# A change to a kernel

A Trainium2 kernel in raw Bass. Each change is traced through the code before it is run; then its result is given, and at the end why.

## The inputs

From the reference program:

~~~python
kernel_name = 'mk_gnn_resnorm_d4_gnn_r16_100e24'
~~~

The reference program's inputs, by name, type and shape:

~~~text
x: float32 [6250, 160]
src: int32 [100000]
dst: int32 [100000]
edge_attr_16: float32 [100000, 16]
edge_attr_3: float32 [100000, 3]
edge_attr_4: float32 [100000, 4]
edge_attr_64: float32 [100000, 64]
edge_attr_8: float32 [100000, 8]
node_vec1: float32 [6250, 1]
L0_gnn_ln1_w0: float32 [64]
L0_gnn_ln1_b0: float32 [64]
L0_gnn_ln1_w1: float32 [32]
L0_gnn_ln2_w0: float32 [64]
L0_gnn_ln2_b0: float32 [64]
L0_gnn_ln2_w1: float32 [32]
L0_gnn_msrc_ws: float32 [64, 64]
L0_gnn_msrc_wv: float32 [32, 32]
L0_gnn_mdst_ws: float32 [64, 64]
L0_gnn_mdst_bs: float32 [64]
L0_gnn_mdst_wv: float32 [32, 32]
L0_gnn_rw1: float32 [64, 64]
L0_gnn_rb1: float32 [64]
L0_gnn_rg1: float32 [64]
L0_gnn_rbe1: float32 [64]
L0_gnn_rw2: float32 [64, 64]
L0_gnn_rb2: float32 [64]
L0_gnn_rg2: float32 [64]
L0_gnn_rbe2: float32 [64]
L0_gnn_rw3: float32 [64, 224]
L0_gnn_roff: float32 [224]
L0_gnn_lin_ws: float32 [96, 128]
L0_gnn_lin_bs: float32 [128]
L0_gnn_lin_wv: float32 [128, 32]
L0_gnn_alpha_dot: float32 [8, 8]
L0_gnn_proj_ws: float32 [64, 64]
L0_gnn_proj_bs: float32 [64]
L0_gnn_proj_wv: float32 [32, 32]
L0_gnn_f1_ws: float32 [64, 192]
L0_gnn_f1_bs: float32 [192]
L0_gnn_f1_wv: float32 [32, 64]
L0_gnn_f2_ws: float32 [128, 64]
L0_gnn_f2_bs: float32 [64]
L0_gnn_f2_wv: float32 [64, 32]
L1_gnn_W_skip0: float32 [64, 96]
L1_gnn_W_skip1: float32 [32, 32]
L1_gnn_W_nl0: float32 [64, 64]
L1_gnn_W_nl1: float32 [32, 32]
L1_gnn_W_fc1: float32 [64, 64]
L1_gnn_W_fc2: float32 [64, 224]
L1_gnn_W_out_s: float32 [96, 96]
L1_gnn_W_out_v: float32 [128, 32]
L2_gnn_gamma_s: float32 [64]
L2_gnn_beta_s: float32 [64]
L2_gnn_gamma_v: float32 [32]
L2_gnn_Ws_src: float32 [64, 64]
L2_gnn_Wv_src: float32 [32, 32]
L2_gnn_Ws_dst: float32 [64, 64]
L2_gnn_Wv_dst: float32 [32, 32]
L2_gnn_W_rbf: float32 [16, 224]
L2_gnn_W_alpha: float32 [96, 64]
L2_gnn_alpha_dot: float32 [1, 4, 16]
L2_gnn_Ws_val: float32 [96, 64]
L2_gnn_Wv_val: float32 [128, 32]
L2_gnn_Wg: float32 [64, 32]
L2_gnn_w2_ss: float32 [64]
L2_gnn_w2_sv: float32 [64]
L2_gnn_w2_vs: float32 [32]
L2_gnn_w2_vv0: float32 [32]
L2_gnn_w2_vv1: float32 [32]
L2_gnn_Ws_vlin: float32 [96, 64]
L2_gnn_Wv_vlin: float32 [128, 32]
L2_gnn_Wps: float32 [64, 64]
L2_gnn_Wpv: float32 [32, 32]
L3_gnn_W_sc_s: float32 [64, 64]
L3_gnn_W_sc_v: float32 [32, 32]
L3_gnn_W1_s: float32 [64, 64]
L3_gnn_W1_v: float32 [32, 32]
L3_gnn_W2_s: float32 [96, 64]
L3_gnn_W2_v: float32 [96, 32]
L3_gnn_W3: float32 [96, 1]
L3_gnn_fcW1: float32 [8, 64]
L3_gnn_fcW2: float32 [64, 192]
~~~

## The kernel

This version passes the check below. Parts that the changes do not touch are left out, as marked.

~~~python
from contextlib import ExitStack
import numpy as np
import concourse.bass as bass
from concourse import mybir
F32 = mybir.dt.float32
I32 = mybir.dt.int32
ALU = mybir.AluOpType
ACT = mybir.ActivationFunctionType
AX = mybir.AxisListType
P = 128
N_NODES, N_EDGES = 6250, 100000
C0, C1 = 64, 32
C1V = 3 * C1
CX = C0 + C1V
G = 4
PAIRS = -(-N_NODES // (P * 2 * G))
NT = PAIRS * 2 * G
ET = 784
NPAD, EPAD = P * NT, P * ET
TM = 4
# ... lines 21 to 27 stand in the diff
ER = 16
SUM_W = (168, None, 164, 384)
SQ3 = float(np.sqrt(np.float32(3.0)))
class Names:
# ... lines 32 to 34 left out
    def release(self):
        self.nc.clear_and_free_semaphores(list(self.sems.values()))
        self.nc.all_engine_barrier()
    def sb(self, name, shape, dt=F32):
        return self.ctx.enter_context(self.nc.sbuf_tensor(f"{self.tag}_{name}", shape, dt))
    def ps(self, name, shape):
        return self.ctx.enter_context(self.nc.psum_tensor(f"{self.tag}_{name}", shape, F32))
    def sem(self, name):
        if name not in self.sems:
            self.sems[name] = self.nc.alloc_semaphore(f"{self.tag}_{name}")
        return self.sems[name]
def wait(eng, sem, value):
    if not isinstance(value, int) or value > 0:
        eng.wait_ge(sem, value)
def wait_apart(eng, sem, value, passed):
    if not isinstance(value, int):
        eng.wait_ge(sem, value)
        eng.sem_inc(passed, 1)
    elif value > 0:
        eng.wait_ge(sem, value)
# ... lines 55 to 59 left out
        def i_of(skew, more=0):
            i = n - skew
            return (i, i % ring, i // ring) if 0 <= i < n_macros + more else None
        return i_of
    def looped(j, s):
        def i_of(skew, more=0):
            u = (s - skew) % ring
            part = (s - skew - u) // ring
            return (j + part) * ring + u, u, j + part
# ... lines 69 to 83 left out
def bcast(ap, axis, n):
    ap = ap.unsqueeze(axis)
    shape = list(ap.shape)
    shape[axis] = n
    return ap.to_broadcast(shape)
# ... lines 89 to 92 left out
def setup(nc, ctx, D):
    N = Names(nc, ctx, "w")
    W = {}
    loads = []
    def tile(name, shape, *parts, dt=F32):
        W[name] = N.sb(name, shape, dt)
        loads.extend((W[name], region, src) for region, src in parts)
    def whole(name, shape, src):
# ... lines 101 to 179 left out
    tile("l3_w2_s", [96, 65], ((slice(0, 96), slice(0, 64)), D["L3_gnn_W2_s"]), ((slice(0, 96), slice(64, 65)), D["L3_gnn_W3"]))
    whole("l3_w2_v", [96, 32], D["L3_gnn_W2_v"])
    cleared = [k for k in W if k not in ("x", "na", "ident", "tri", "spare", "half", "norm", "unsorted", "lane", "shift", "keep", "block", "last")]
    with ExitStack() as inner:
        L = Names(nc, inner, "setup")
        filled, loaded, shaped, wiped = L.sem("filled"), L.sem("loaded"), L.sem("shaped"), L.sem("wiped")
# ... lines 186 to 205 left out
        def _(dve):
# ... lines 207 to 236 left out
            def scale(k, rows, cols, by):
                t = W[k][rows, cols]
                link(nc.vector.tensor_scalar(t, t, by, None, ALU.mult))
            A = slice(None)
# ... lines 241 to 244 left out
            dve.sem_inc(L.sem("values"), 1)
# ... lines 246 to 250 left out
            scale("l2_adot", A, A, 0.8)
            scale("l2b_t0", slice(96, 128), slice(0, 32), float(np.sqrt(0.5)))
            scale("l2b_t1", slice(0, 64), slice(64, 128), float(np.sqrt(0.5)))
            scale("l2b_t0", A, slice(32, 128), W["l2_w2"][:, 0:1])
            scale("l2b_t1", A, slice(0, 64), W["l2_w2"][:, 1:2])
            scale("l2b_t1", A, slice(128, 160), W["l2_w2"][:, 1:2])
# ... lines 257 to 265 stand in the diff
            scale("l3_sc_s", A, A, 1.0 / 8)
            scale("l3_sc_v", A, A, 1.0 / float(np.sqrt(32.0)))
            scale("l3_w2_s", A, slice(0, 64), f)
            scale("l3_w2_s", A, slice(64, 65), 0.1 * f)
            scale("l3_w2_s", slice(64, 96), A, 1.0 / SQ3)
            scale("l3_w2_v", A, A, f)
# ... lines 272 to 276 left out
        def _(sp):
            sp.dma_start(W["x"][:, :, :], D["x"].rearrange("(t p) c -> p t c", p=P)).then_inc(loaded, 16)
            sp.dma_start(W["na"][:, :], D["node_vec1"].rearrange("a b -> (a b)").rearrange("(t p) -> p t", p=P), allow_slow_non_contiguous=True).then_inc(loaded, 16)
            sp.dma_start(dst[:, :], D["dst"]).then_inc(loaded, 16)
# ... lines 281 to 291 left out
            pe.wait_ge(L.sem("values"), 1)
# ... lines 293 to 301 left out
def edge_tables(nc, W, D):
    with ExitStack() as ctx:
        S = Names(nc, ctx, "tables")
        sem = S.sem
# ... lines 306 to 311 left out
        edges, at = S.sb("edges", [BOUNDS, 1]), S.sb("at", [BOUNDS, 1])
# ... lines 313 to 387 left out
        def _(dve):
            tt, ts, stt, copy = nc.vector.tensor_tensor, nc.vector.tensor_scalar, nc.vector.scalar_tensor_tensor, nc.vector.tensor_copy
# ... lines 390 to 424 left out
            dve.wait_ge(sem("turned"), 1)
# ... lines 426 to 428 left out
    at = lambda r, c: (slice(r, r + C1), slice(c, c + C1))
# ... lines 430 to 433 left out
    width = max(o + s.shape[1] for s, o in scalar) + more
# ... lines 435 to 442 left out
    width = flat.shape[1] // shares
# ... lines 444 to 451 left out
    loaded, scaled = S.sem("vec_loaded"), S.sem("dirs")
# ... lines 453 to 460 left out
def comp(ap, n=3):
    return ap.rearrange("p t (d c) -> p t d c", d=n)
def dirs_of(dirs, i, a, b):
    return bcast(dirs[:, bass.ds(i * TM, TM), a:b], 3, C1)
def dve_cross(nc, dve, i, O, tmp, Y, c0, X, u0, S, tag):
    first, second, done = S.sem(tag + "_first"), S.sem(tag + "_second"), S.sem(tag + "_done")
    wait(dve, done, i)
    T = lambda n, a, b: comp(tmp[:, n, :, C1 * a:C1 * b], b - a)
    tt = nc.vector.tensor_tensor
# ... lines 470 to 487 left out
    tt = nc.vector.tensor_tensor
# ... lines 489 to 504 left out
    tt(F[:, :, X_D:X_D + C1], psW[:, :, 160:192], dot[:, :, :], ALU.mult).then_inc(S.sem("products"), 1)
def pe_message_maps(nc, pe, i, k, FT, o, W, w, rows, S, tag, ahead):
# ... lines 507 to 512 left out
    nc.tensor.matmul(o[:, scalars + C1:scalars + P], f[:, 2 * P:3 * P], W[w + "_t2"][:, :], start=False, stop=True,
                     skip_group_check=True).then_inc(S.sem(tag + "_linear"), 1)
# ... lines 515 to 518 left out
def pe_turn(nc, pe, i, k, F, psF, ident, S, tag, ahead, groups=3):
    wait_apart(pe, S.sem(tag + "_FT"), i * TM + k + 1 - ahead, S.sem("pe_passed"))
    for g in range(groups):
        last = nc.tensor.transpose(psF[:, P * g:P * g + P], F[:, k, P * g:P * g + P], ident[:, :])
    last.then_inc(S.sem(tag + "_turned"), 1)
def pe_maps(nc, pe, i, k, FT, o, W, w, scalars, S, tag, ahead):
    first, second = scalars + C1, scalars + P
# ... lines 526 to 530 left out
    nc.tensor.matmul(o[:, second:second + C1V], f[0:96, 2 * P:3 * P], W[w + "_t2"][:, :], start=True, stop=True,
                     skip_group_check=True).then_inc(S.sem(tag + "_linear"), 1)
# ... lines 533 to 539 left out
def act_move(nc, act, i, k, FT, psF, S, tag, width=F_W):
# ... lines 541 to 563 left out
def scatter_tensors(S, width):
    return dict(krow=[S.sb(f"krow{u}", [P, TM, P], I32) for u in range(2)],
                kcol=[S.sb(f"kcol{u}", [P, TM], I32) for u in range(2)],
                same=[S.sb(f"same{u}", [P, TM, P]) for u in range(2)], early=S.sb("early", [P, TM, P]), count=S.sb("count", [P, TM]),
                away=S.sb("away", [P, TM]), row=[S.sb(f"row{u}", [P, TM], I32) for u in range(2)],
                sums=[S.sb(f"sums{u}", [P, TM, width]) for u in range(2)])
def sp_keys(sp, i, u, j, T, D, key, S):
    wait_apart(sp, S.sem("rows"), i - 1, S.sem("sp_passed"))
# ... lines 572 to 574 left out
def dve_rows(nc, dve, i, u, j, T, W, S):
    dve.wait_ge(S.sem(f"keys{u}"), (j + 1) * 32)
    wait(dve, S.sem("summed"), (i - 1) * TM)
    nc.vector.tensor_tensor(T["same"][u][:, :, :], T["krow"][u][:, :, :], bcast(T["kcol"][u][:, :], 2, P),
                            ALU.is_equal).then_inc(S.sem("same"), 1)
    dve.wait_ge(S.sem("same"), i + 1)
    wait(dve, S.sem("rows"), i)
    for k in range(TM):
        nc.vector.tensor_tensor_reduce(T["early"][:, k, :], T["same"][u][:, k, :], W["tri"][:, :], 1.0, 0.0, ALU.mult, ALU.add,
                                       T["count"][:, k:k + 1]).then_inc(S.sem("counted"), 1)
# ... lines 585 to 588 left out
    nc.vector.scalar_tensor_tensor(out=T["away"][:, :], in0=T["count"][:, :], scalar=1.0, in1=T["away"][:, :], op0=ALU.min,
                                   op1=ALU.mult).then_inc(S.sem("away"), 1)
    dve.wait_ge(S.sem("away"), 2 * i + 2)
# ... lines 592 to 610 stand in the diff
    for k in range(TM):
        wait_apart(pool, S.sem("sums"), i * TM + k + 1, passed)
        wait_apart(pool, S.sem(f"added{k}"), i * 16, passed)
        pool.indirect_dma_start(acc[k], bass.IndirectOffsetOnAxis(T["row"][u][:, k:k + 1], 0), T["sums"][u][:, k, :], None,
                                compute_op=ALU.add).then_inc(S.sem(f"added{k}"), 16)
def layer0_edges(nc, W, D, logits):
    LAG = 3
    WEIGHTS, PRODUCT, TURN, CROSS, LAST = *range(2 * LAG, 2 * LAG + 3), 2 * LAG + 4, 2 * LAG + 5
    RING = 4
    with ExitStack() as ctx:
        S = Names(nc, ctx, "e0")
        sem = S.sem
        dirs, sp_dirs, dve_dirs = load_directions(nc, S, D, W["norm"][0])
        pair = lambda name, shape: [S.sb(f"{name}{u}", shape) for u in range(2)]
# ... lines 625 to 637 left out
        xb, th = S.sb("xb", [P, TM, 64]), S.sb("th", [P, TM, 64])
        psH, psT = S.ps("psH", [P, 2 * TM, 64]), S.ps("psT", [P, 512])
# ... lines 640 to 692 left out
                    nc.scalar.activation(th[:, :, :], xb[:, :, :], ACT.Tanh, scale=0.5).then_inc(sem("th"), 1)
# ... lines 694 to 713 left out
        def _(pe):
            passed = sem("pe_passed")
            def body(i_of_ring):
                i_of = by_two(i_of_ring)
                def hidden():
# ... lines 719 to 721 left out
                    first, second = not isinstance(j, int) or j < NM, not isinstance(j, int) or j >= LAG
# ... lines 723 to 740 left out
                    wait_apart(pe, sem("products"), m[0] + 1, passed)
# ... lines 742 to 761 left out
                    wait_apart(pe, sem("products"), i, passed)
# ... lines 763 to 796 left out
                    wait(dve, sem("products"), i)
# ... lines 798 to 800 left out
                    dve.wait_ge(sem("th"), i + 1)
# ... lines 802 to 826 left out
def dve_products(nc, dve, i, psW, msg, msg0, prod, dot, F, r, S, ready, free, ready0=None):
    tt = nc.vector.tensor_tensor
# ... lines 829 to 843 left out
    tt(F[:, :, F_D:F_D + C1], psW[:, :, 160:192], dot[:, :, :], ALU.mult).then_inc(S.sem("products"), 1)
# ... lines 845 to 848 left out
    rows = D["y0_t"].rearrange("t p -> (t p)").rearrange("(c n) -> c n", c=8)
# ... lines 850 to 872 left out
def sorted_maxima(nc, W, D, logits, probs, H, tag, chunks=()):
    with ExitStack() as ctx:
        S = Names(nc, ctx, tag)
# ... lines 876 to 885 left out
        sem = S.sem
# ... lines 887 to 963 left out
        S = Names(nc, ctx, tag)
        sem = S.sem
# ... lines 966 to 969 left out
            before, total, away = S.sb("before", [P, TM]), S.sb("total", [P, TM]), S.sb("away", [P, TM])
# ... lines 971 to 976 left out
        moved = 3 * TM if first else 2 * TM
# ... lines 978 to 996 left out
                    wait_apart(sp, sem("moved"), i * 16 * moved, sem("sp_passed"))
# ... lines 998 to 1007 left out
                sp.wait_ge(sem("moved"), NM * 16 * moved)
# ... lines 1009 to 1043 left out
                            pool.indirect_dma_start(to, bass.IndirectOffsetOnAxis(place[:, k:k + 1], 0), src[:, k, :], None).then_inc(sem("moved"), 16)
# ... lines 1045 to 1104 left out
                    dve.wait_ge(sem("rows"), 16)
                    nc.vector.tensor_copy(targets[:, :], rows[:, :, 13].bitcast(I32)).then_inc(sem("targets"), 1)
def softmax_weights(nc, W, D, logits, probs, H, tag, scaled=()):
    with ExitStack() as ctx:
        S = Names(nc, ctx, tag)
        sem = S.sem
# ... lines 1111 to 1125 left out
        def _(dve):
# ... lines 1127 to 1135 left out
            for n_chunk, c in enumerate(chunks):
                x, n, whole = probs[:, c, :], logits[:, c, :], power[:, c, :]
# ... lines 1138 to 1164 left out
def attention_sums(nc, W, D, layer, H, tag):
    width = CX + H
    sums = D["sums"][layer]
    with ExitStack() as ctx:
        S = Names(nc, ctx, tag)
        sem = S.sem
        ring = lambda name, shape, n, dt=F32: [S.sb(f"{name}{u}", shape, dt) for u in range(n)]
        RING = 4
# ... lines 1173 to 1175 left out
        psS = [S.ps(f"psS{u}", [P, 512]) for u in range(RING)]
        values, weights = blocks_of(D["val"]), blocks_of(D["probs"][H])
# ... lines 1178 to 1210 left out
                    wait_apart(pool, sem("summed"), i - RING + 1, sem("pool_passed"))
# ... lines 1212 to 1223 left out
                    wait(dve, sem("summed"), i - RING + 1)
# ... lines 1225 to 1230 left out
                    dve.wait_ge(sem("summed"), i + 1)
# ... lines 1232 to 1239 left out
        def _(pe):
            passed = sem("pe_passed")
            def body(i_of):
                if m := i_of(SUM):
# ... lines 1244 to 1250 left out
                    last.then_inc(sem("summed"), 1)
            steps(pe, V, LAST, body, RING)
        @block.scalar
        def _(act):
            def body(i_of):
                if m := i_of(0):
# ... lines 1257 to 1260 left out
                    at = act.value_load(W["block"][0:1, bass.ds(i, 1)], min_val=0, max_val=NM - 1)
                    act.dma_start(key[u][:, :], block_at(targets, at)).then_inc(sem(f"in{u}"), 16)
# ... lines 1263 to 1275 stand in the diff
        h = [S.sb(f"h{u}", [64, ME]) for u in range(2)]
# ... lines 1277 to 1285 stand in the diff
        @block.sync
        def _(sp):
# ... lines 1288 to 1297 left out
        def _(pool):
            def body(i_of):
                if m := i_of(LAST):
                    pool_scatter(nc, pool, *m, T, acc, S)
                if m := i_of(0):
                    pool_gather(nc, pool, *m, ix, (D["tab_src"],), (g,), S, (sem("products"), m[0] - 1))
            steps(pool, NM, LAST, body)
            for k in range(TM):
                pool.wait_ge(sem(f"added{k}"), 16 * NM)
# ... lines 1307 to 1312 stand in the diff
                    wait_apart(pe, sem(f"es{u}"), (j + 1) * 16, passed)
                    wait_apart(pe, sem("h"), i, passed)
# ... lines 1315 to 1321 stand in the diff
                    wait_apart(pe, sem("products"), i - 1, passed)
# ... lines 1323 to 1328 stand in the diff
            def body(i_of):
                if m := i_of(0):
                    i, u, j = m
                    act.wait_ge(sem("pre"), i + 1)
# ... lines 1333 to 1342 stand in the diff
                if m := i_of(1):
                    i, u, j = m
                    psW = psWs[u]
                    dve.wait_ge(sem(f"gathered{u}"), (j + 1) * 16 * TM)
# ... lines 1347 to 1353 stand in the diff
                    tt(comp(xw[:, :, :]), bcast(psW[:, :, 192:224], 2, 3), v, ALU.mult)
                    dve.wait_ge(sem("prod"), i + 1)
                    nc.vector.tensor_reduce(dot[:, :, :], prod[:, :, :].rearrange("p t (d c) -> p t c d", d=3), AX.X, ALU.add)\
                        .then_inc(sem("dot"), 1)
                    wait(dve, sem("summed"), (i - 1) * TM)
                    tt(R[:, :, 0:C0], psW[:, :, 0:64], s, ALU.mult)
# ... lines 1360 to 1365 left out
                    X = lambda a, b: comp(xw[:, :, C1 * a:C1 * b], b - a)
# ... lines 1367 to 1373 left out
                    last.then_inc(sem("products"), 1)
                    dve_rows(nc, dve, i, u, j, T, W, S)
            steps(dve, NM, LAST, body)
def plain_convolution(nc, W, D, tag):
    GATHER, PRE, WEIGHTS, PRODUCT, SUM, TOTAL, STORE = 2, 3, 4, 5, 6, 7, 8
    TURN, LAST, RING, ROWS4 = GATHER, STORE, 8, 4
    width = SUM_W[3]
    sums = D["sums"][3]
    with ExitStack() as ctx:
        S = Names(nc, ctx, tag)
        sem = S.sem
# ... lines 1385 to 1389 left out
        rows, total = ring("rows", [P, TM, width], 2), ring("total", [P, width], RING)
        psE, psH = S.ps("psE", [ER * TM, 512]), S.ps("psH", [64, 512])
        psWs = [S.ps(f"psW{u}", [P, TM, 256]) for u in range(2)]
        psS = [S.ps(f"psS{u}", [P, 512]) for u in range(2)]
# ... lines 1394 to 1401 left out
                    wait_apart(sp, sem("products"), i - RING + 1, sem("sp_passed"))
# ... lines 1403 to 1420 left out
                    wait_apart(pool, sem("products"), i - ROWS4 + 1, passed)
# ... lines 1422 to 1430 left out
            passed = sem("pe_passed")
# ... lines 1432 to 1447 left out
                    wait_apart(pe, sem("products"), i - 1, passed)
# ... lines 1449 to 1454 left out
                    wait_apart(pe, sem("products"), i + 1, passed)
# ... lines 1456 to 1458 left out
                    last.then_inc(sem("summed"), 1)
# ... lines 1460 to 1466 left out
                    wait(act, sem("products"), i - 1)
# ... lines 1468 to 1494 left out
                    wait(dve, sem("products"), i)
# ... lines 1496 to 1501 left out
                    wait(dve, sem("summed"), i - 1)
# ... lines 1503 to 1510 left out
                    tt(R[:, :, C0:96], psW[:, :, 160:192], dot[:, :, :], ALU.mult).then_inc(sem("products"), 1)
# ... lines 1512 to 1515 left out
                    dve.wait_ge(sem("summed"), i + 1)
# ... lines 1517 to 1523 left out
def layer2_edges(nc, W, D, logits):
    JOIN, PRODUCT, TURN, CROSS, SECOND_IN, TURN2, CROSS2, LAST = 1, 2, 3, 5, 6, 7, 9, 10
    RING = 4
    with ExitStack() as ctx:
        S = Names(nc, ctx, "e2")
        sem = S.sem
        pair = lambda name, shape: [S.sb(f"{name}{u}", shape) for u in range(2)]
# ... lines 1531 to 1604 left out
                            wait(act, sem("gated"), i - RING + 1)
# ... lines 1606 to 1618 left out
            passed = sem("pe_passed")
# ... lines 1620 to 1625 left out
                        wait_apart(pe, sem("products"), i, passed)
# ... lines 1627 to 1630 left out
                    wait_apart(pe, sem("products"), m[0] + 1, passed)
# ... lines 1632 to 1649 left out
            pe.wait_ge(sem("padded"), 2)
            steps(pe, NM, LAST, body, RING)
        @block.vector
        def _(dve):
# ... lines 1654 to 1661 left out
                nc.vector.memset(f[:, :, 96:128], 0.0).then_inc(sem("padded"), 1)
            def body(i_of_ring):
# ... lines 1664 to 1666 left out
                    wait(dve, sem("products"), i)
# ... lines 1668 to 1674 left out
                    tt(V2, comp(O[i_of_ring(SECOND_IN)[1]][:, :, VEC:VEC + C1V]), bcast(F2[u][:, :, F2_W:F2_W + C1], 2, 3), ALU.mult).then_inc(sem("gated"), 1)
# ... lines 1676 to 1678 left out
                    wait(dve, sem("products"), i)
# ... lines 1680 to 1689 left out
                    dve.wait_ge(sem("gated"), i + 1)
# ... lines 1691 to 1700 left out
                        .then_inc(sem("summed"), 1)
# ... lines 1702 to 1708 left out
                if m := i_of_ring(CROSS2):
# ... lines 1710 to 1714 left out
                    X = lambda a, b: thirds[:, :, 0:2 * b - 1:2, 0:C1] if a == 0 else comp(O2[u][:, :, 160 + C1 * a:160 + C1 * b], b - a)
# ... lines 1716 to 1718 left out
                    dve.wait_ge(sem("summed"), i + 1)
                    tt(logits[:, bass.ds(i * TM, TM), :], lsum[:, :, :], O[u][:, :, LIN:VEC], ALU.add).then_inc(sem("logit"), 1)
            steps(dve, NM, LAST, body, RING)
class Group:
    def __init__(self, S, n, post, pre, n_tab, H):
        self.n = n
        sb = lambda name, shape, dt=F32: S.sb(f"{name}_{n}", shape, dt)
        self.done, self.loaded, self.stored = (S.sem(f"{name}_{n}") for name in ("done", "loaded", "stored"))
        self.part, self.low, self.copied = (S.sem(f"{name}_{n}") for name in ("part", "low", "copied"))
        self.cen, self.sqr, self.nrm, self.res, self.out = (sb(name, [P, G, CX]) for name in ("cen", "sqr", "nrm", "res", "out"))
        self.st, self.attr = sb("st", [P, 2, G]), sb("attr", [P, 2, G])
        self.sT, self.vT = sb("sT", [65, G * P]), sb("vT", [96, G * P])
        self.psA, self.psB = S.ps(f"psA_{n}", [P, G * 256]), S.ps(f"psB_{n}", [P, G * 256])
        self.second = self.psA[:, G * P:2 * G * P]
        self.wideA, self.wideB = (t[:, :].rearrange("p (t c) -> p t c", t=G) for t in (self.psA, self.psB))
        if post is not None:
            self.ag = [sb(f"ag{k}", [P, G, ACC_W[post]]) for k in range(TM if post == 1 else 1)]
        if post in (0, 2):
            self.den, self.ratio = sb("den", [P, G, H]), sb("ratio", [P, G, H])
        if post == 0:
            self.th, self.fv = sb("th", [P, G, 64]), sb("fv", [P, G, 192])
            self.sc, self.scT = sb("sc", [P, G, P]), sb("scT", [P, G * P])
# ... lines 1741 to 1750 stand in the diff
        if pre is not None:
            self.tab = sb("tab", [P, n_tab, G, CX])
        else:
            self.final = sb("final", [P, G, CX])
def node_phase(nc, W, D, post, pre):
    PI = float(np.pi)
    norms = W["norm"][(pre or 0)] if pre in (0, 1) else None
    stages = []
# ... lines 1759 to 1772 stand in the diff
            stats("ln2_")
# ... lines 1774 to 1780 stand in the diff
            stages += ["angle", "attr", "turns", "turns_i", "turns_f", "reduce", "shift", "shift_gt", "shift_in", "sine", "skip_attr",
                       "conv_attr", "mix_a", "mix_b", "mix_c", "whole"]
        stats("end_")
    if pre is not None:
        if pre in (0, 2):
            stats("pre_")
        stages += ["turn_p", "move_p", "tables", "move_t"]
        if pre == 3:
            stages += ["tab_attr"]
    L = len(stages)
# ... lines 1791 to 1797 stand in the diff
        S = Names(nc, ctx, f"n{post}{pre}".replace("None", "x"))
        sem = S.sem
        both = [Group(S, n, post, pre, n_tab, H) for n in range(2)]
        X = lambda B, j: W["x"][:, bass.ds((j * 2 + B.n) * G, G), :]
        NA = lambda B, j: W["na"][:, bass.ds((j * 2 + B.n) * G, G)]
        rows = lambda t, g: t.rearrange("(t p) c -> p t c", p=P)[:, bass.ds(g * G, G), :]
        block = ctx.enter_context(nc.Block())
        def at(eng, name, B, j):
            eng.wait_ge(B.done, 1 + j * L + index[name])
# ... lines 1807 to 1854 left out
        def _(pe):
            ident = W["ident"]
            def turn(src, a, b, to, base=0):
                for t in range(G):
                    last = nc.tensor.transpose(to[0:b - a, base + P * t:base + P * t + P], src[:, t, a:b], ident[:, :])
                return last
            def times(to, a, *pairs):
                for t in range(G):
                    for n, (f, w) in enumerate(pairs):
                        last = nc.tensor.matmul(to[:, t, a:a + w.shape[1]], f[:, P * t:P * t + P], w, start=(n == 0), stop=(n == len(pairs) - 1),
                                                skip_group_check=True)
                return last
            def at(eng, name, B, j):
                wait_apart(eng, B.done, 1 + j * L + index[name], sem("pe_passed"))
            pe.wait_ge(sem("ones"), 2)
            with pe.Fori(0, PAIRS) as j:
# ... lines 1871 to 1882 left out
                if post == 0:
                    for B in both:
                        at(pe, "turn_n", B, j)
                        turn(B.nrm, 0, C0, B.psA)
                        turn(B.nrm, C0, CX, B.psA, SECOND).then_inc(B.done, 1)
                    for B in both:
                        at(pe, "f1", B, j)
                        times(B.wideB, 0, (B.sT[:, :], W["l0_f1_s"][:, :]))
                        times(B.wideA, 0, (B.vT[:, :], W["l0_f1_v"][:, :])).then_inc(B.done, 1)
                    for B in both:
                        at(pe, "turn_f", B, j)
                        turn(B.sc, 0, P, B.psA)
                        turn(B.fv, 0, P, B.psA, SECOND)
                        turn(B.fv, P, 192, B.psB).then_inc(B.done, 1)
                    for B in both:
# ... lines 1898 to 1943 stand in the diff
                        at(pe, "turn_p", B, j)
                        turn(src, 0, C0, B.psA)
                        turn(src, C0, CX, B.psA, SECOND).then_inc(B.done, 1)
                    for B in both:
                        at(pe, "tables", B, j)
                        times(B.wideB, 0, (B.sT[0:W[f"l{pre}_tab_s"].shape[0], :], W[f"l{pre}_tab_s"][:, :]))
                        times(B.wideA, 0, (B.vT[:, :], W[f"l{pre}_tab_v"][:, :])).then_inc(B.done, 1)
        @block.scalar
        def _(act):
            def move(to, src, n, scale=1.0, bias=0.0):
                if isinstance(scale, float) and isinstance(bias, float):
                    return nc.scalar.activation(to[0:n, :], src[0:n, 0:G * P], ACT.Copy)
                return nc.scalar.activation(to[0:n, :], src[0:n, 0:G * P], ACT.Identity, scale=scale, bias=bias)
# ... lines 1957 to 1962 left out
            with act.Fori(0, PAIRS) as j:
# ... lines 1964 to 1968 left out
                if post == 0:
# ... lines 1970 to 1984 left out
                    for B in both:
                        at(act, "gate_v", B, j)
                        for t in range(G):
                            last = nc.scalar.activation(B.fv[:, t, :], B.wideA[:, t, 0:192], ACT.Copy, scale=B.attr[:, 1, t:t + 1])
                        last.then_inc(B.done, 1)
                    for B in both:
                        at(act, "move_f", B, j)
# ... lines 1992 to 2007 stand in the diff
                        move(B.vT, B.second, 96).then_inc(B.done, 1)
# ... lines 2009 to 2018 stand in the diff
                        nc.scalar.activation(B.whole_t[:, :, :], B.ang[:, :, :], ACT.Sin).then_inc(B.done, 1)
                if post is not None:
# ... lines 2021 to 2046 left out
        def _(dve):
            tt, ts, stt = nc.vector.tensor_tensor, nc.vector.tensor_scalar, nc.vector.scalar_tensor_tensor
# ... lines 2049 to 2052 left out
            def stats_eq(tag, source, j, dv, eps):
# ... lines 2054 to 2067 left out
                for B in both:
                    at(dve, tag + "var", B, j)
                    ts(B.st[:, 0, :], B.st[:, 0, :], 1.0 / C0, eps, ALU.mult, ALU.add)
                    ts(B.st[:, 1, :], B.st[:, 1, :], 1.0 / dv, eps, ALU.mult, ALU.add).then_inc(B.done, 1)
                for B in both:
                    at(dve, tag + "norm", B, j)
                    tt(B.nrm[:, :, 0:C0], B.cen[:, :, 0:C0], bcast(B.st[:, 0, :], 2, C0), ALU.mult)
                    tt(B.nrm[:, :, C0:CX], vectors(B), bcast(B.st[:, 1, :], 2, C1V), ALU.mult).then_inc(B.done, 1)
# ... lines 2076 to 2093 stand in the diff
                        at(dve, "denom", B, j)
                        ts(B.den[:, :, :], total(B), 1e-12 if post == 0 else 1e-16, None, ALU.add).then_inc(B.done, 1)
# ... lines 2096 to 2116 left out
                if post == 0:
# ... lines 2118 to 2131 left out
                    for B in both:
                        at(dve, "f2_bias", B, j)
                        tt(B.out[:, :, 0:C0], B.wideB[:, :, 0:C0], bcast(W["l0_f2_b"][:, :], 1, G), ALU.add)
                        nc.vector.tensor_copy(B.out[:, :, C0:CX], B.wideB[:, :, C0:CX]).then_inc(B.done, 1)
# ... lines 2136 to 2138 left out
                    for B in both:
                        at(dve, "both", B, j)
                        tt(B.out[:, :, :], B.out[:, :, :], B.res[:, :, :], ALU.add).then_inc(B.done, 1)
                    for B in both:
                        at(dve, "whole", B, j)
# ... lines 2144 to 2154 stand in the diff
                if post == 2:
                    for B in both:
                        at(dve, "twice", B, j)
                        tt(B.out[:, :, :], B.res[:, :, :], B.wideB[:, :, 0:CX], ALU.add).then_inc(B.done, 1)
                    for B in both:
                        at(dve, "whole", B, j)
                        tt(B.res[:, :, :], B.res[:, :, :], B.out[:, :, :], ALU.add).then_inc(B.done, 1)
# ... lines 2162 to 2262 left out
def graph_network(nc, D):
# ... lines 2264 to 2272 left out
    with ExitStack() as ctx:
# ... lines 2274 to 2276 left out
        for layer, H, edges in ((0, 8, layer0_edges), (2, 4, layer2_edges)):
            with ExitStack() as inner:
                logits = inner.enter_context(nc.sbuf_tensor(f"logits{layer}", [P, ET, H], F32))
                edges(nc, W, D, logits)
                arrange(nc, W, D, logits, H, f"u{layer}", layer == 0)
                probs = inner.enter_context(nc.sbuf_tensor(f"probs{layer}", [P, ET, H], F32))
# ... lines 2283 to 2307 left out
def kernel(**inputs):
# ... lines 2309 to 2330 left out
    D["val"] = nc.dram_tensor("val", (P, ET, CX), F32, kind="Internal").ap()
# ... lines 2332 to 2339 left out
~~~

## The check

Each version is built for the chip and then run in the instruction-level simulator with its race detector on. The run must end, and the outputs must be finite and agree with the reference within bounds. A version can fail by a data race, a semaphore race, a deadlock, NaN or inf, wrong values, a read of memory that it has not written, or a refusal by the build. The simulator fills memory that was never written with NaN and refuses most reads of bytes that still belong to an earlier tile. The race detector takes semaphore waits and drains, with what follows from them, as order. Queue order serves between TensorE's matmuls and transposes, except in the row-tile case below; on another engine it does not order a compute instruction's write after an earlier compute instruction's read, whatever the distance. It also counts as data races, when nothing orders them, two engines on one PSUM bank and 32-partition quadrant, reads included; two matmuls from different row tiles of one tiling mode into one bank and quadrant; and two Pool instructions in which different Q7 cores both read or both write the same 16 partitions, the cores being counted from each operand's start partition. A wait on an engine's compute instruction covers its earlier compute instructions. Most reads of SBUF or PSUM bytes last written under another tensor's name are refused, padding included.

## Change 1, to the kernel above

~~~diff
--- before.py
+++ after.py
@@ -21,7 +21,7 @@
 NM = ET // TM
 ME = TM * P
 ROWS = NPAD + P
-ACC_W = (168, 480, 164, 384)
+ACC_W = (168, 192, 164, 384)
 NBIG = -1.0e30
 BOUNDS = 48
 V = NM + BOUNDS
@@ -257,9 +257,10 @@
             scale("l2b_t0", slice(96, 128), slice(0, 32), W["l2_w2"][96:128, 2:3])
             scale("l2b_t1", slice(0, 64), slice(64, 128), W["l2_w2"][0:64, 2:3])
             scale("l1_out_s", A, A, 1.0 / 32)
-            scale("l1_out_v", slice(0, 64), A, SQ3 / 32)
-            scale("l1_out_v", slice(64, 96), A, 1.0 / 32)
-            scale("l1_out_v", slice(96, 128), A, SQ3 / 32 / float(np.sqrt(2.0)))
+            scale("l1_out_v", slice(0, 64), A, SQ3 / 64)
+            scale("l1_out_v", slice(64, 96), A, 1.0 / 64)
+            scale("l1_out_v", slice(96, 128), A, SQ3 / 64 / float(np.sqrt(2.0)))
+            scale("l1_skip_v", A, A, 0.5)
             f = 1.0 / 8 / float(np.sqrt(10.0)) / float(np.sqrt(96.0))
             scale("l3_tab_s", A, A, 1.0 / 8)
             scale("l3_tab_v", A, A, 1.0 / float(np.sqrt(32.0)))
@@ -592,19 +593,6 @@
     for k in range(TM):
         wait(dve, S.sem(f"added{k}"), (i - 1) * 16)
     nc.vector.tensor_tensor(T["row"][u][:, :], T["away"][:, :], T["kcol"][u][:, :], ALU.add).then_inc(S.sem("rows"), 1)
-def pe_sums(nc, pe, i, u, T, values, psS, S, ready):
-    passed = S.sem("pe_passed")
-    wait_apart(pe, S.sem("same"), i + 1, passed)
-    wait_apart(pe, *ready, passed)
-    for k in range(TM):
-        wait_apart(pe, S.sem("sums"), i * TM + k - len(psS) + 1, passed)
-        nc.tensor.matmul(psS[(k) % len(psS)], T["same"][u][:, k, :], values[:, k, :], start=True, stop=True)\
-            .then_inc(S.sem("summed"), 1)
-def act_sums(nc, act, i, u, j, T, psS, S):
-    for k in range(TM):
-        wait(act, S.sem(f"added{k}"), (i - 1) * 16)
-        act.wait_ge(S.sem("summed"), i * TM + k + 1)
-        nc.scalar.activation(T["sums"][u][:, k, :], psS[k % len(psS)], ACT.Copy).then_inc(S.sem("sums"), 1)
 def pool_scatter(nc, pool, i, u, j, T, acc, S):
     passed = S.sem("pool_passed")
     wait_apart(pool, S.sem("rows"), i + 1, passed)
@@ -1263,13 +1251,13 @@
                     act.dma_start(pb[u][:, :, :].rearrange("p t h -> p (t h)"), block_at(weights, at)).then_inc(sem(f"in{u}"), 16)
             steps(act, V, LAST, body, RING)
 def cross_convolution(nc, W, D, gather_by, sum_by, tag):
-    wn, width = 224, 96 + 3 * 128
+    wn, width, out = 224, 4 * P, C0 + C1 + C1V
     acc = D["acc"][1]
     with ExitStack() as ctx:
         S = Names(nc, ctx, tag)
         dirs, sp_dirs, dve_dirs = load_directions(nc, S, D, W["norm"][1])
         Y = lambda i, a, b: dirs_of(dirs, i, a, b)
-        T = scatter_tensors(S, width)
+        T = scatter_tensors(S, out)
         es = [S.sb(f"es{u}", [64, ME]) for u in range(2)]
         ix = [S.sb(f"ix{u}", [P, 1, TM], I32) for u in range(2)]
         g = [S.sb(f"g{u}", [P, TM, CX]) for u in range(2)]
@@ -1277,9 +1265,9 @@
         prod, dot, bs = S.sb("prod", [P, TM, C1V]), S.sb("dot", [P, TM, C1]), S.sb("bs", [P, TM, C0])
         xw, tmp = S.sb("xw", [P, TM, C1V]), S.sb("tmp", [P, TM, C1V])
         rows = [S.sb(f"rows{u}", [P, TM, width]) for u in range(2)]
-        psH, psS = S.ps("psH", [64, 512]), S.ps("psS", [P, 2, 512])
+        turned = [S.sb(f"turned{u}", [P, width]) for u in range(2)]
+        psH, psS, psP = S.ps("psH", [64, 512]), S.ps("psS", [P, 2, 512]), S.ps("psP", [P, 512])
         psWs = [S.ps(f"psW{u}", [P, TM, 256]) for u in range(2)]
-        banks = [psS[:, k, 0:width] for k in range(2)]
         sem = S.sem
         LAST = 3
         block = ctx.enter_context(nc.Block())
@@ -1307,6 +1295,21 @@
         @block.tensor
         def _(pe):
             passed = sem("pe_passed")
+            def sums(i, u, k):
+                wait_apart(pe, sem("moved"), i * TM + k - 1, passed)
+                for c in range(4):
+                    last = nc.tensor.matmul(psS[:, k % 2, P * c:P * c + P], rows[u][:, k, P * c:P * c + P], T["same"][u][:, k, :],
+                                            start=True, stop=True, skip_group_check=True)
+                last.then_inc(sem("summed"), 1)
+            def project(i, k):
+                wait_apart(pe, sem("moved"), i * TM + k + 1, passed)
+                wait_apart(pe, sem("sums"), i * TM + k, passed)
+                f, o = turned[k % 2], psP
+                nc.tensor.matmul(o[:, 0:96], f[0:96, 0:P], W["l1_out_s"][:, :], start=True, stop=True, skip_group_check=True)
+                for d in range(3):
+                    last = nc.tensor.matmul(o[:, 96 + C1 * d:96 + C1 * d + C1], f[:, P * d + P:P * d + 2 * P], W["l1_out_v"][:, :],
+                                            start=True, stop=True, skip_group_check=True)
+                last.then_inc(sem("projected"), 1)
             def body(i_of):
                 if m := i_of(0):
                     i, u, j = m
@@ -1315,7 +1318,12 @@
                     nc.tensor.matmul(psH[:, :], W["l1_fc1"][:, :], es[u][:, :], start=True, stop=True).then_inc(sem("pre"), 1)
                 if m := i_of(2):
                     i, u, j = m
-                    pe_sums(nc, pe, i, u, T, rows[u], banks, S, (sem("products"), i + 1))
+                    wait_apart(pe, sem("same"), i + 1, passed)
+                    wait_apart(pe, sem("products"), i + 1, passed)
+                    sums(i, u, 0)
+                    for k in range(1, TM):
+                        sums(i, u, k)
+                        project(i, k - 1)
                 if m := i_of(0):
                     i, u, j = m
                     wait_apart(pe, sem("h"), i + 1, passed)
@@ -1323,6 +1331,9 @@
                     for k in range(TM):
                         last = nc.tensor.matmul(psWs[u][:, k, 0:wn], h[u][:, P * k:P * k + P], W["l1_fc2"][:, :], start=True, stop=True)
                     last.then_inc(sem("weights"), 1)
+                if m := i_of(2):
+                    project(m[0], TM - 1)
+            pe.wait_ge(sem("padded"), 2)
             steps(pe, NM, LAST, body)
         @block.scalar
         def _(act):
@@ -1333,10 +1344,25 @@
                     wait(act, sem("weights"), i - 1)
                     nc.scalar.activation(h[u][:, :], psH[:, :], ACT.Relu).then_inc(sem("h"), 1)
                 if m := i_of(2):
-                    act_sums(nc, act, *m, T, banks, S)
+                    i, u, j = m
+                    def move(k):
+                        act.wait_ge(sem("summed"), i * TM + k + 1)
+                        wait(act, sem("projected"), i * TM + k - 1)
+                        nc.scalar.activation(turned[k % 2][:, :], psS[:, k % 2, :], ACT.Copy).then_inc(sem("moved"), 1)
+                    def result(k):
+                        wait(act, sem(f"added{k}"), (i - 1) * 16)
+                        act.wait_ge(sem("projected"), i * TM + k + 1)
+                        nc.scalar.activation(T["sums"][u][:, k, :], psP[:, 0:out], ACT.Copy).then_inc(sem("sums"), 1)
+                    move(0)
+                    for k in range(1, TM):
+                        move(k)
+                        result(k - 1)
+                    result(TM - 1)
             steps(act, NM, LAST, body)
         @block.vector
         def _(dve):
+            for R in rows:
+                nc.vector.memset(R[:, :, 96:P], 0.0).then_inc(sem("padded"), 1)
             dve_dirs(dve)
             tt = nc.vector.tensor_tensor
             def body(i_of):
@@ -1347,7 +1373,7 @@
                     wait(dve, sem("products"), i)
                     R = rows[u]
                     s, v = g[u][:, :, 0:C0], comp(g[u][:, :, C0:CX])
-                    D3 = R[:, :, 96:width].rearrange("p t (d c) -> p t d c", d=3)
+                    D3 = R[:, :, P:width].rearrange("p t (d c) -> p t d c", d=3)
                     tt(comp(prod[:, :, :]), v, Y(i, 0, 3), ALU.mult).then_inc(sem("prod"), 1)
                     dve.wait_ge(sem("weights"), i + 1)
                     tt(bs[:, :, :], psW[:, :, 64:128], s, ALU.mult)
@@ -1741,10 +1767,9 @@
             self.fvTa, self.fvTb = sb("fvTa", [P, G * P]), sb("fvTb", [64, G * P])
         if post == 1:
             self.th = sb("th", [P, G, C1])
-        if post in (1, 3):
-            self.gT = [sb(f"gT{d}", [P if post == 1 else 96, G * P]) for d in range(3)]
+        if post == 3:
+            self.gT = [sb(f"gT{d}", [96, G * P]) for d in range(3)]
             self.aT = sb("aT", [96, G * P])
-        if post == 3:
             self.ang, self.whole_t = sb("ang", [P, 2, G]), sb("whole_t", [P, 2, G])
             self.turns_i = sb("turns_i", [P, 2, G], I32)
             self.skip = sb("skip", [P, G, CX])
@@ -1759,14 +1784,14 @@
     def stats(tag):
         stages.extend(tag + n for n in ("mean", "scale_mean", "centre", "square", "sum", "var", "root", "norm"))
     if post is not None:
-        stages += ["pair", "sum"] if post == 1 else ["pair"]
+        stages += ["copy", "turn_x", "move_x", "product", "pair", "sum", "joined"] if post == 1 else ["pair"]
         if post in (0, 2):
             stages += ["denom", "recip", "ratio", "share"] if post == 0 else ["denom", "recip", "share"]
         if post == 0:
             stages += ["bias", "merged"]
-        if post in (1, 3):
+        if post == 3:
             stages += ["turn_s", "move_s", "turn_v", "move_v", "turn_x", "move_x", "product", "product_v"]
-        else:
+        elif post in (0, 2):
             stages += ["turn_a", "move_a", "product"]
         if post == 0:
             stages += ["residual"]
@@ -1774,7 +1799,7 @@
             stages += ["turn_n", "move_n", "f1", "attr", "scalars", "gate_t", "gate_v", "gated", "turn_f", "move_f", "f2", "f2_bias",
                        "f2_attr", "both", "whole"]
         if post == 1:
-            stages += ["silu", "gate_t", "gate_half", "gated", "whole"]
+            stages += ["silu", "gate_t", "gated", "whole"]
         if post == 2:
             stages += ["twice", "whole"]
         if post == 3:
@@ -1791,7 +1816,7 @@
     index = {n: k for k, n in enumerate(stages)}
     SECOND = G * P
     n_tab = {0: 2, 2: 2, 1: 1, 3: 1}[pre] if pre is not None else 1
-    used = None if post is None else "turn_a" if post in (0, 2) else "move_v"
+    used = {None: None, 0: "turn_a", 1: "whole", 2: "turn_a", 3: "move_v"}[post]
     H = ACC_W[post] - CX if post in (0, 2) else 1
     HS, HV = C0 // H, C1 // H
     with ExitStack() as ctx:
@@ -1898,46 +1923,38 @@
                         at(pe, "f2", B, j)
                         times(B.wideB, 0, (B.scT[:, :], W["l0_f2_s"][:, :]))
                         times(B.wideB, C0, (B.fvTa[:, :], W["l0_f2_va"][:, :]), (B.fvTb[:, :], W["l0_f2_vb"][:, :])).then_inc(B.done, 1)
-                if post in (1, 3):
-                    per = 128 if post == 1 else 96
+                if post == 3:
                     for B in both:
                         at(pe, "turn_s", B, j)
                         turn(B.ag[0], 0, 96, B.psA)
-                        turn(B.ag[0], 96, 96 + per, B.psA, SECOND).then_inc(B.done, 1)
+                        turn(B.ag[0], 96, 192, B.psA, SECOND).then_inc(B.done, 1)
                     for B in both:
                         at(pe, "turn_v", B, j)
-                        turn(B.ag[0], 96 + per, 96 + 2 * per, B.psA)
-                        turn(B.ag[0], 96 + 2 * per, 96 + 3 * per, B.psA, SECOND).then_inc(B.done, 1)
+                        turn(B.ag[0], 192, 288, B.psA)
+                        turn(B.ag[0], 288, 384, B.psA, SECOND).then_inc(B.done, 1)
+                if post in (1, 3):
                     for B in both:
                         at(pe, "turn_x", B, j)
                         for t in range(G):
                             nc.tensor.transpose(B.psA[0:64, P * t:P * t + P], B.res[:, t, 0:C0], ident[:, :])
                             last = nc.tensor.transpose(B.psA[0:96, SECOND + P * t:SECOND + P * t + P], B.res[:, t, C0:CX], ident[:, :])
                         last.then_inc(B.done, 1)
-                    if post == 1:
-                        for B in both:
-                            at(pe, "product", B, j)
-                            times(B.wideB, 0, (B.aT[:, :], W["l1_out_s"][:, :]), (B.sT[0:64, :], W["l1_skip_s"][:, :])).then_inc(B.done, 1)
-                        for B in both:
-                            at(pe, "product_v", B, j)
-                            for t in range(G):
-                                c = slice(P * t, P * t + P)
-                                nc.tensor.matmul(B.wideA[:, t, 0:C1V], B.vT[:, c], W["l1_skip_v"][:, :], start=True, stop=False, skip_group_check=True)
-                                for d in range(3):
-                                    last = nc.tensor.matmul(B.wideA[:, t, C1 * d:C1 * d + C1], B.gT[d][:, c], W["l1_out_v"][:, :], start=False,
-                                                            stop=True, skip_group_check=True)
-                            last.then_inc(B.done, 1)
-                    else:
-                        for B in both:
-                            at(pe, "product", B, j)
-                            times(B.wideB, 0, (B.aT[:, :], W["l3_w2_s"][:, :]))
-                            for d in range(3):
-                                last = times(B.wideB, 65 + C1 * d, (B.gT[d][:, :], W["l3_w2_v"][:, :]))
-                            last.then_inc(B.done, 1)
-                        for B in both:
-                            at(pe, "product_v", B, j)
-                            times(B.wideA, 0, (B.sT[0:64, :], W["l3_sc_s"][:, :]))
-                            times(B.wideA, C0, (B.vT[:, :], W["l3_sc_v"][:, :])).then_inc(B.done, 1)
+                if post == 1:
+                    for B in both:
+                        at(pe, "product", B, j)
+                        times(B.wideB, 0, (B.sT[0:64, :], W["l1_skip_s"][:, :]))
+                        times(B.wideB, 96, (B.vT[:, :], W["l1_skip_v"][:, :])).then_inc(B.done, 1)
+                if post == 3:
+                    for B in both:
+                        at(pe, "product", B, j)
+                        times(B.wideB, 0, (B.aT[:, :], W["l3_w2_s"][:, :]))
+                        for d in range(3):
+                            last = times(B.wideB, 65 + C1 * d, (B.gT[d][:, :], W["l3_w2_v"][:, :]))
+                        last.then_inc(B.done, 1)
+                    for B in both:
+                        at(pe, "product_v", B, j)
+                        times(B.wideA, 0, (B.sT[0:64, :], W["l3_sc_s"][:, :]))
+                        times(B.wideA, C0, (B.vT[:, :], W["l3_sc_v"][:, :])).then_inc(B.done, 1)
                 if pre is not None:
                     for B in both:
                         src = B.nrm if pre in (0, 2) else B.out
@@ -1992,16 +2009,16 @@
                         move(B.scT, B.psA, P)
                         move(B.fvTa, B.second, P)
                         move(B.fvTb, B.psB, 64).then_inc(B.done, 1)
-                if post in (1, 3):
-                    per = 128 if post == 1 else 96
+                if post == 3:
                     for B in both:
                         at(act, "move_s", B, j)
                         move(B.aT, B.psA, 96)
-                        move(B.gT[0], B.second, per).then_inc(B.done, 1)
+                        move(B.gT[0], B.second, 96).then_inc(B.done, 1)
                     for B in both:
                         at(act, "move_v", B, j)
-                        move(B.gT[1], B.psA, per)
-                        move(B.gT[2], B.second, per).then_inc(B.done, 1)
+                        move(B.gT[1], B.psA, 96)
+                        move(B.gT[2], B.second, 96).then_inc(B.done, 1)
+                if post in (1, 3):
                     for B in both:
                         at(act, "move_x", B, j)
                         move(B.sT, B.psA, 64)
@@ -2009,10 +2026,10 @@
                 if post == 1:
                     for B in both:
                         at(act, "silu", B, j)
-                        nc.scalar.activation(B.out[:, :, 0:C0], B.wideB[:, :, 0:C0], ACT.Silu).then_inc(B.done, 1)
+                        nc.scalar.activation(B.out[:, :, 0:C0], B.ag[0][:, :, 0:C0], ACT.Silu).then_inc(B.done, 1)
                     for B in both:
                         at(act, "gate_t", B, j)
-                        nc.scalar.activation(B.th[:, :, :], B.wideB[:, :, C0:96], ACT.Tanh, scale=0.5).then_inc(B.done, 1)
+                        nc.scalar.activation(B.th[:, :, :], B.ag[0][:, :, C0:96], ACT.Tanh, scale=0.5).then_inc(B.done, 1)
                 if post == 3:
                     for B in both:
                         at(act, "sine", B, j)
@@ -2076,18 +2093,26 @@
             for B in both:
                 nc.vector.memset(B.sT[64:65, :], 1.0).then_inc(sem("ones"), 1)
             with dve.Fori(0, PAIRS) as j:
-                if post is not None:
+                if post == 1:
+                    for B in both:
+                        at(dve, "copy", B, j)
+                        nc.vector.tensor_copy(B.res[:, :, :], X(B, j)).then_inc(B.done, 1)
                     for B in both:
                         at(dve, "pair", B, j)
-                        dve.wait_ge(B.loaded, (j + 1) * 16 * (TM if post == 1 else G))
-                        if post == 1:
-                            tt(B.ag[0][:, :, :], B.ag[0][:, :, :], B.ag[1][:, :, :], ALU.add)
-                            tt(B.ag[2][:, :, :], B.ag[2][:, :, :], B.ag[3][:, :, :], ALU.add)
+                        dve.wait_ge(B.loaded, (j + 1) * 16 * TM)
+                        tt(B.ag[0][:, :, :], B.ag[0][:, :, :], B.ag[1][:, :, :], ALU.add)
+                        tt(B.ag[2][:, :, :], B.ag[2][:, :, :], B.ag[3][:, :, :], ALU.add).then_inc(B.done, 1)
+                    for B in both:
+                        at(dve, "sum", B, j)
+                        tt(B.ag[0][:, :, :], B.ag[0][:, :, :], B.ag[2][:, :, :], ALU.add).then_inc(B.done, 1)
+                    for B in both:
+                        at(dve, "joined", B, j)
+                        tt(B.ag[0][:, :, :], B.ag[0][:, :, :], B.wideB[:, :, 0:192], ALU.add).then_inc(B.done, 1)
+                elif post is not None:
+                    for B in both:
+                        at(dve, "pair", B, j)
+                        dve.wait_ge(B.loaded, (j + 1) * 16 * G)
                         nc.vector.tensor_copy(B.res[:, :, :], X(B, j)).then_inc(B.done, 1)
-                    if post == 1:
-                        for B in both:
-                            at(dve, "sum", B, j)
-                            tt(B.ag[0][:, :, :], B.ag[0][:, :, :], B.ag[2][:, :, :], ALU.add).then_inc(B.done, 1)
                 if post in (0, 2):
                     total = lambda B: B.ag[0][:, :, CX:CX + H]
                     for B in both:
@@ -2144,11 +2169,11 @@
                         tt(B.res[:, :, :], B.out[:, :, :], X(B, j), ALU.add).then_inc(B.done, 1)
                 if post == 1:
                     for B in both:
-                        at(dve, "gate_half", B, j)
-                        ts(B.th[:, :, :], B.th[:, :, :], 0.5, 0.5, ALU.mult, ALU.add).then_inc(B.done, 1)
-                    for B in both:
                         at(dve, "gated", B, j)
-                        tt(comp(B.out[:, :, C0:CX]), comp(B.wideA[:, :, 0:C1V]), bcast(B.th[:, :, :], 2, 3), ALU.mult).then_inc(B.done, 1)
+                        for d in range(3):
+                            last = stt(out=B.out[:, :, C0 + C1 * d:C0 + C1 * d + C1], in0=B.th[:, :, :], scalar=1.0,
+                                       in1=B.ag[0][:, :, 96 + C1 * d:96 + C1 * d + C1], op0=ALU.add, op1=ALU.mult)
+                        last.then_inc(B.done, 1)
                     for B in both:
                         at(dve, "whole", B, j)
                         tt(B.res[:, :, :], B.res[:, :, :], B.out[:, :, :], ALU.add).then_inc(B.done, 1)
~~~

### Trace

1. The hunks in order:
 - `ACC_W[1]` 480 → 192: acc rows, `ag` tiles.
 - Setup scales: `l1_out_v` halved, new `scale("l1_skip_v", A, A, 0.5)`.
 - `pe_sums` and `act_sums` removed.
 - Cross convolution tensors: `width` 512, `out` 192, `T["sums"]` 192 wide, new `turned`, new PSUM `psP`.
 - PE: `sums` and `project`, semaphores `summed`, `moved`, `projected`, `sums`, wait on `padded`.
 - ACT: `move` and `result`. DVE: memset of columns 96:128, `D3` starting at P.
 - Node phase: `gT`/`aT` only for post 3, new stage list, `used`, PE product, ACT moves, silu/tanh sources, DVE copy/pair/sum/joined/gated.

2. Accumulator width. `out = C0 + C1 + C1V` = 64+32+96 = 192, equal to `ACC_W[1]` and to the last dim of `ag`. The scatter sends `T["sums"][u][:, k, :]`, 192 wide. The lines that allocate, clear and load acc are left out. The clearing has `width = flat.shape[1] // shares` with `shares` unseen; nothing printed shows a remainder. No fault is printed.

3. Space. PSUM: psH 1 bank, psS 2, psP 1 and psWs 2 × 2 (4·256 fp32 = 4 KiB each), so 8 of 8. SBUF per partition: sums falls from 15360 to 6144 bytes, rows rises from 15360 to 16384, turned adds 4096; net −4096. Both fit, provided the left-out lines add no PSUM.

4. Algebra of the sums. The old result was same^T @ values. The new matmul takes `rows[u][:, k, P*c:P*c+P]` as stationary and `T["same"][u][:, k, :]` as moving, which gives (same^T @ values)^T in four 128-column blocks. Block 0 is 96 scalar features plus 32 pads; blocks 1–3 are the three vector components, because `D3 = R[:, :, P:width]` with d=3 has 128 columns each. `project` takes `f[0:96, 0:P]` against `l1_out_s` and `f[:, P*d+P:P*d+2*P]` against `l1_out_v`, giving [128 edges, 96] and three [128, 32] blocks at 96, 128 and 160. The products are linear, so projecting before the scatter-add agrees with projecting afterwards.

5. Are the pad columns read before a write? Block 0's stationary covers columns 96:128. DVE does `nc.vector.memset(R[:, :, 96:P], 0.0)` on both buffers, each incrementing `padded`, and PE does `pe.wait_ge(sem("padded"), 2)` before `steps`. The pads lie apart from `D3` and from the scalar columns, so the zeros persist. The four matmuls fill all 512 columns of the bank before `move` copies them. This closes.

6. psS slots. With n = 4i+k, the bank is k%2 and equals n%2 since TM is 4. `sums` waits for moved ≥ n−1, so moves 0..n−2 are done, the last of which emptied this bank. First trip: n=0 waits −1 and n=1 waits 0, both skipped; n=2 waits for 1, the move of n=0. Middle: n=41 waits for 40, move 39. Last: n=783 waits for 782, move 781, same parity. ACT may read bank (n−1)%2 while PE writes n%2: different banks, no collision.

7. `turned` slots. `move(k)` waits for summed ≥ n+1 and projected ≥ n−1, so project n−2 has finished reading the buffer. `project` waits for moved ≥ n+1, so its buffer is filled. Both directions are ordered.

8. psP is single. `project` n waits for sums ≥ n, so result n−1 has read it; `result` waits for projected ≥ n+1. PE writing while ACT reads is excluded. Every matmul has `start=True` and clears the bank's bits, but the Trainium skill's PSUM page says only bits go and data stays; none of these matmuls accumulates, so earlier columns survive.

9. `T["sums"][u]` and `same[u]`. `result` waits on `added{k}` (i−1)*16, the completed scatter of i−2. `summed` still rises once per k, so the DVE waits on `(i - 1) * TM` still cover the reads of `rows[u]` and `same[u]` at i−2. `sums` still rises by one per k for the Pool wait.

10. Does the handshake lock? PE order is S0, S1, P0, S2, P1, S3, P2, weights matmul, P3. ACT order is M0, M1, R0, M2, R1, M3, R2, R3.
 - M0, M1 follow S0, S1. P0 needs moved 1. R0 needs P0.
 - S2 needs moved 1; M2 needs S2 and P0. P1 needs moved 2 and R0; R1 needs P1.
 - S3 needs moved 2; M3 needs S3 and P1. P2 needs moved 3 and R1; R2 needs P2.
 - PE then waits for `h`, which ACT produced earlier in the same body: its relu stands before M0 and needs only `pre` and older `weights`.
 - The weights matmul waits for products of an earlier step. P3 needs moved 4 and R2; R3 follows P3.
 No cycle appears.

11. Across engines: DVE at i needs weights i+1 (PE step i), summed from i−2 (PE step i) and added from i−2 (Pool step i+1). That scatter needs R3 of i−2, at step i, which depends on DVE only up to i−2 or rows i−2. Pool's gather for i is issued at step i, before the scatter of i−2. The loop closes without a circle, and the three-step skew drains the last block.

12. Operand legality. Each matmul output stays within one bank: 128 columns in psS, 96 or 32 in psP. K is 96 or 128, all from partition 0, so no second row tile enters. ACT reads PSUM and writes fp32 SBUF. Pool touches no PSUM. Legal.

13. Node stages for post 1: copy, turn_x, move_x, product, pair, sum, joined, silu, gate_t, gated, whole. DVE issues copy, pair, sum, joined, gated, whole; PE turn_x, product; ACT move_x, silu, gate_t. Each engine's order follows the list and each stage increments `B.done` once per B, so the count L holds. `pair` puts its increment on the second add, which covers the first; the two adds are disjoint, and `sum` waits on `done`.

14. Bytes of each stage: `copy` fills `res` before turn_x reads it. `product` writes wideB 0:96 from `sT[0:64]` and 96:192 from `vT`, both moved from psA in move_x; the K=64 and K=96 matmuls both start at row 0. `joined` adds wideB 0:192 to `ag[0]`. PE's next psB write, `tables`, comes later in the `done` chain.

15. Is `ag` reloaded too early? The last reader is now `gated`. `used` becomes "whole"; by the `at` form, reaching index["whole"] means every earlier stage, `gated` included, has completed. The SP lines are left out, but post 3 supports that meaning: "move_v" follows `turn_v`, its last `ag` read. This closes on that pattern.

16. Gate scaling. Old: vec·(0.5·th + 0.5). New: `scalar=1.0 ... op0=ALU.add, op1=ALU.mult` gives (th+1)·vec, with vec halved through `l1_out_v` (SQ3/64, 1/64) and `l1_skip_v` (0.5). Both contributions halve, so the value is equal. The scalar half keeps 1/32 and the unscaled skip. Component layout is d-major at 96+32d on both sides. `scale` goes through `link` like its neighbours; `link` itself is left out.

17. Post 3 and posts 0/2: `gT` and `aT` remain for post 3 at 96 rows, and 192, 288 and 384 equal the old 96+per sums. The `elif post is not None` branch keeps wait and copy. No printed reader remains for the removed stages `gate_half` or `product_v` of post 1, nor any printed call of `pe_sums` or `act_sums`.

18. Weighing: no fault found. The riskiest new access is the single bank psP, written by PE each k and read by ACT; `wait_apart(pe, sem("sums"), i * TM + k, passed)` closes it. The residue is the unseen clearing and loading of the narrower accumulator. The forecast is a pass.

Verdict before the run: it passes the check (chance of passing: 86 in 100).

### Result

The version passed the check. It also gave the right result on a Trainium2 chip.

## Why change 1 passed

A near version failed with a data race:

~~~text
PsumBankConflict: PSUM bank conflict (core 0): Activation READ(e1_psP) and the earlier PE WRITE(e1_psP) both use PSUM bank 3, partitions 0-31, and nothing orders them: the earlier instruction is PE instruction #10378 and engine Activation is only synchronized with PE instructions through #10370.
Prior Instruction I-9355 :  PE Matmult out=[dt.float32@e1_psP_set+416:[[512, 128], [1, 32]]] in=[dt.float32@w_l1_out_v_set:[[32, 128], [1, 32]], dt.float32@e1_turned1_set+384:[[512, 128], [1, 128]]] start_tensor_calc=True stop_tensor_calc=True tile_size=(128, 128) tile_position=(0, 0)  update:S[e1_projected]++1
[cut]
~~~

From that version to this one:

~~~diff
--- before.py
+++ after.py
@@ -1267,5 +1267,5 @@
         rows = [S.sb(f"rows{u}", [P, TM, width]) for u in range(2)]
         turned = [S.sb(f"turned{u}", [P, width]) for u in range(2)]
-        psH, psS, psP = S.ps("psH", [64, 512]), S.ps("psS", [P, 2, 512]), S.ps("psP", [P, 2, 256])
+        psH, psS, psP = S.ps("psH", [64, 512]), S.ps("psS", [P, 2, 512]), S.ps("psP", [P, 512])
         psWs = [S.ps(f"psW{u}", [P, TM, 256]) for u in range(2)]
         sem = S.sem
@@ -1304,6 +1304,6 @@
             def project(i, k):
                 wait_apart(pe, sem("moved"), i * TM + k + 1, passed)
-                wait_apart(pe, sem("sums"), i * TM + k - 1, passed)
-                f, o = turned[k % 2], psP[:, k % 2, :]
+                wait_apart(pe, sem("sums"), i * TM + k, passed)
+                f, o = turned[k % 2], psP
                 nc.tensor.matmul(o[:, 0:96], f[0:96, 0:P], W["l1_out_s"][:, :], start=True, stop=True, skip_group_check=True)
                 for d in range(3):
@@ -1353,5 +1353,5 @@
                         wait(act, sem(f"added{k}"), (i - 1) * 16)
                         act.wait_ge(sem("projected"), i * TM + k + 1)
-                        nc.scalar.activation(T["sums"][u][:, k, :], psP[:, k % 2, 0:out], ACT.Copy).then_inc(sem("sums"), 1)
+                        nc.scalar.activation(T["sums"][u][:, k, :], psP[:, 0:out], ACT.Copy).then_inc(sem("sums"), 1)
                     move(0)
                     for k in range(1, TM):
~~~

The place most easily broken is `psP`, one 2 KiB bank that PE writes and ACT reads on every k. Two lines hold it. `wait_apart(pe, sem("sums"), i * TM + k, passed)` makes project n wait until result n−1 has finished its read. `act.wait_ge(sem("projected"), i * TM + k + 1)` makes result n wait for the last matmul of project n. PE and ACT therefore alternate on the bank.

The near version declared `psP` as `[P, 2, 256]`: two halves of 1 KiB each, both in that same bank. It waited only for `i * TM + k - 1`, so project n could run while result n−1 was still reading the other half. The message names exactly this: an Activation read of `e1_psP` against a PE write at `e1_psP_set+416`, both in bank 3, partitions 0-31, unordered. Offset 416 is 256 + 160, the third vector block of the odd half.

The rule stands in the task's check and in the Trainium skill's PSUM page: two engines on one bank and quadrant collide even at disjoint columns. Separating slots by column is therefore no protection. The three differing hunks, one bank-wide slot and a wait one higher, remove the overlap.

The trace in hindsight. The forecast was right. Step 8 decided it: "`project` n waits for sums ≥ n, so result n−1 has read it", with step 18 naming `psP` the riskiest access. Step 6 tests the same rule on psS, where k%2 selects whole 2 KiB banks.

Recounted: 8 PSUM banks in step 3; the net −4096 bytes from 15360 − 6144 = 9216 saved against 1024 + 4096 added; 783 as the last n, from 196 × 4 − 1.

Steps 2 and 15 rested on left-out lines, the acc allocation and clearing and the SP loads; the pass settles both for the simulator, and the chip gave the right result too.

To carry over. When two slots of a PSUM tensor alternate between PE and ACT, check that each slot fills a whole 2 KiB bank. If both share one, check that PE's wait covers the latest read of the bank, not just the read of its own columns.
